# A change to a kernel

A Trainium2 kernel in raw Bass. Each change is traced through the code before it is run; then its result is given, and at the end why.

## The inputs

From the reference program:

~~~python
kernel_name = 'mk_conv_seq_d2_conv_nhwc384_r2_1a9451'
~~~

The reference program's inputs, by name, type and shape:

~~~text
x: float32 [8, 32, 32, 192]
L0_conv_w1: float32 [32, 17, 8, 24, 24, 2]
L0_conv_b1: float32 [32, 17, 8, 24, 2]
L0_conv_norm1_w: float32 [192]
L0_conv_norm1_b: float32 [192]
L0_conv_norm2_w: float32 [192]
L0_conv_norm2_b: float32 [192]
L0_conv_mlp_w1: float32 [192, 768]
L0_conv_mlp_b1: float32 [768]
L0_conv_mlp_w2: float32 [768, 192]
L0_conv_mlp_b2: float32 [192]
L1_conv_norm1_scale: float32 [192]
L1_conv_norm1_bias: float32 [192]
L1_conv_Wu: float32 [192, 192]
L1_conv_bu: float32 [192]
L1_conv_Wg: float32 [192, 192]
L1_conv_bg: float32 [192]
L1_conv_A: float32 [192, 192]
L1_conv_norm2_scale: float32 [192]
L1_conv_norm2_bias: float32 [192]
L1_conv_mlp_w1: float32 [192, 768]
L1_conv_mlp_b1: float32 [768]
L1_conv_mlp_w2: float32 [768, 192]
L1_conv_mlp_b2: float32 [192]
~~~

## The kernel

This version passes the check below. Parts that the changes do not touch are left out, as marked.

~~~python
import itertools
from contextlib import ExitStack
import numpy as np
import concourse.bass as bass
from concourse import mybir
F32 = mybir.dt.float32
F32R = mybir.dt.float32r
ALU = mybir.AluOpType
ACT = mybir.ActivationFunctionType
P = 128
B, H, W, C = 8, 32, 32, 192
WF = W // 2 + 1
NB, BS = 8, 24
HID = 4 * C
TOK = B * H * W
NT = TOK // P
TPB = NT // B
HH = P // W
HALF = C // 2
NH = NB // 2
NG = WF // 2
GT = 4
NGRP = NT // GT
LATE = 4 * TPB
ROWS = P // 2
GTOK = GT * P
MT = HID // P
C1 = C - P
STEPS = 8
RING = 4
# ... lines 31 to 44 left out
    def order(shape, axes):
        return np.arange(P).reshape(shape).transpose(axes).reshape(-1)
# ... lines 47 to 56 left out
    first, nyquist = np.zeros((P, P)), np.zeros((P, 2 * H))
# ... lines 58 to 67 left out
def block_ones():
    s = np.zeros((HALF + NH, 3, NH, B, 2 * H))
    for n in range(NH):
        s[HALF + n, 1, n] = 1
    s = s.reshape(HALF + NH, -1)
    s[0:HALF, 0:NH] = np.kron(np.eye(NH), np.ones((BS, 1)))
    return s.astype(np.float32)
def quarters(tile_, image):
    for e, c in itertools.product(range(2), range(2)):
        yield tile_[ROWS * c:ROWS * (c + 1), e::2, :], image[ROWS * e:ROWS * (e + 1), c ^ e::2, :]
def passed(eng, sem, value):
    if not isinstance(value, int) or value > 0:
        eng.wait_ge(sem, value)
def words(tile_):
    return itertools.cycle([tile_[:, k:k + 1] for k in range(tile_.shape[1])])
def held(nc, dve, scratch, sem, value):
    passed(dve, sem, value)
    nc.vector.memset(next(scratch), 0.0)
def rolled(eng, count, body, head=1, tail=2):
    for i in range(head):
        body(i)
    with eng.Fori(head, count - tail) as i:
        body(i)
    for i in range(count - tail, count):
        body(i)
class Shared:
    def __init__(self, nc, ctx, t):
        sb = lambda name, shape, dt=F32: ctx.enter_context(nc.sbuf_tensor(name, shape, dt))
# ... lines 96 to 101 left out
        self.sem = lambda name: ctx.enter_context(nc.semaphore(name))
# ... lines 103 to 109 left out
        self.a01 = sb("a01", [P, C1])
# ... lines 111 to 119 left out
    def reload(self, sp, slabs):
        x_v = self.t["x"].rearrange("b (t hh) w c -> t (hh w) b c", hh=HH)
        for k in slabs:
            for into, image in quarters(self.X[:, B * k:B * (k + 1), :], x_v[k]):
                sp.dma_start(into, image).then_inc(self.x_back[k // 2], 16)
    def load_table(self, n, func):
        self.nc.scalar.activation(self.tables[:, n:n + 1], self.ident[:, 0:1], func)
# ... lines 127 to 140 left out
    def weights(self, ctx):
        sb = lambda name, shape, dt=F32: ctx.enter_context(self.nc.sbuf_tensor(name, shape, dt))
        self.w1h, self.w1l = sb("w1h", [P, 2, HID], F32R), sb("w1l", [P, 2, HID], F32R)
        self.w2hl = sb("w2hl", [P, MT, 2, C], F32R)
        self.wh, self.wl = (sb(n, [P, SCAN_W], F32R) for n in ("wh", "wl"))
    def mlp_loads(self, pre):
        t = self.t
        raw1 = self.raw[:, 0:2 * HID].rearrange("p (k f) -> p k f", k=2)
        raw2 = self.raw[:, 2 * HID:].rearrange("p (m c) -> p m c", m=MT)
        return [(raw1[:, 0, :], t[pre + "mlp_w1"][0:P]),
                (raw1[0:C1, 1, :], t[pre + "mlp_w1"][P:C]),
                (raw1[C1:P, 1, :], t[pre + "mlp_w1"][P:C]),
                (raw2, t[pre + "mlp_w2"].rearrange("(m p) c -> p m c", p=P))]
    def mlp_splits(self):
        raw1 = self.raw[:, 0:2 * HID].rearrange("p (k f) -> p k f", k=2)
        raw2 = self.raw[:, 2 * HID:].rearrange("p (m c) -> p m c", m=MT)
        return [(raw1[:, 0, :], self.w1h[:, 0, :], self.w1l[:, 0, :]),
                (raw1[:, 1, :], self.w1h[:, 1, :], self.w1l[:, 1, :]),
                (raw2, self.w2hl[:, :, 0, :], self.w2hl[:, :, 1, :])]
# ... lines 160 to 165 left out
        for rows, order, diagonal in ((slice(0, C1), "UG", 0), (slice(C1, P), "GU", 1)):
# ... lines 167 to 173 left out
    def scan_splits(self):
        cuts = [slice(0, SCAN_W // 2), slice(SCAN_W // 2, SCAN_W)]
        return [(self.raw[:, cut], self.wh[:, cut], self.wl[:, cut]) for cut in cuts]
W00, W10 = ({w: slice(2 * P * n + P * k, 2 * P * n + P * (k + 1)) for n, w in enumerate("UGA")} for k in range(2))
# ... lines 178 to 181 left out
SCAN_W = UG11[1].stop
def build(nc, t, out):
    with ExitStack() as ctx:
        sh = Shared(nc, ctx, t)
        F1 = nc.dram_tensor("rows_spectrum", [P, TPB, B * C], F32, kind="Internal").ap()
        fourier(nc, t, sh, sh.XS, F1)
        sh.weights(ctx)
        inverse_rows(nc, t, sh, sh.XS)
        mlp(nc, t, sh, "L0_conv_", "norm2_w", "norm2_b", ACT.Gelu, EPS0, sh.XS, None)
        gated_scan(nc, t, sh)
        mlp(nc, t, sh, "L1_conv_", "norm2_scale", "norm2_bias", ACT.Gelu_apprx_tanh, EPS1, None, out)
def fourier(nc, t, sh, XS, F1):
    X = sh.X
    with ExitStack() as ctx:
        def sb(name, shape, dt=F32):
            return ctx.enter_context(nc.sbuf_tensor(name, shape, dt))
        def sem(name):
            return ctx.enter_context(nc.semaphore(name))
# ... lines 200 to 213 left out
        XT = 3
# ... lines 215 to 219 left out
        S = [spectrum[k][0:HALF + NH, :].rearrange("p (a n b f) -> p a n b f", a=3, n=NH, b=B) for k in range(2)]
        d2 = [sb(f"d2{k}", [P, B, C]) for k in range(2)]
        Y = [sb(f"Y{k}", [P, NH * B, 2, H // 2]) for k in range(2)]
        Z = [sb(f"Z{k}", [P, B, 2, NH, H]) for k in range(2)]
        Zn = sb("Zn", [P, B, NH, H])
        d3 = [sb(f"d3{k}", [P, B * C]) for k in range(2)]
        ps = ctx.enter_context(nc.psum_tensor("psF", [P, 8, 512], F32))
# ... lines 227 to 241 left out
        UNITS, STEP = len(units), 8
        last_of = [2] + [2 * g + 2 for g in range(1, NG)]
        def operations(u, engine):
            halves = 2 if units[u] is None else 1
            return 3 * NH * halves + (NH if u < 2 and engine == "v" else 0)
        spread_by = {e: list(itertools.accumulate(operations(u, e) for u in range(UNITS))) for e in "va"}
        def slots(u):
            if units[u] is None:
                return [(slice(H * s, H * (s + 1)), s) for s in range(2)]
            return [(slice(0, 2 * H), units[u][1])]
        def col_bank(u):
            return 6 if u == 1 else 4
        def scatter(eng, g, k):
            landed = {NG - 2: sh.next_last_in, NG - 1: sh.last_in[k]}.get(g, sh.rows_in[g % 2])
            eng.dma_start(XS[g:P:NG, B * k:B * (k + 1), :].rearrange("p b c -> p (b c)"),
                          d3[g % 2][k:P:TPB, :]).then_inc(landed, 16)
        block = ctx.enter_context(nc.Block())
        @block.sync
        def _(sp):
# ... lines 261 to 268 left out
            def load_piece(u, i):
                r, k, rows = u % RING, i % 2, slice(H // 4 * (i // 2), H // 4 * (i // 2 + 1))
                s, at = (k, WF - 1) if units[u] is None else (units[u][1], 2 * units[u][0] + k)
                into = Wt[r][:, k].rearrange("p h o r -> p h (o r)")
                sp.dma_start(into[0:HALF, rows], w_v[s, at][:, rows]).then_inc(w_in[r], 16)
                if i < 2:
                    sp.dma_start(into[HALF:HALF + NH], b_v[s, at]).then_inc(w_in[r], 16)
# ... lines 276 to 295 left out
            def load(k):
                if k >= XT:
                    pool.wait_ge(normed, TPB // 2 * (k - XT + 1))
                    pool.wait_ge(normed_a, TPB // 2 * (k - XT + 1))
                pool.dma_start(xt[k % XT], x_v[k]).then_inc(x_in[k % XT], 16)
# ... lines 301 to 319 left out
            def root(k):
                act.wait_ge(eps_in, k + 1)
                nc.scalar.activation(sd[k % 2][:, :], mvb[k % 2][:, :, 1], ACT.Sqrt).then_inc(rooted, 1)
            def normalise(k):
                s = k % 2
                act.wait_ge(recip, 2 * k + 2)
                passed(act, rows_done, 4 * (k - 1))
                for b in range(B // 2, B):
                    nc.scalar.activation(xn[s][:, b, :], xt[k % XT][:, b, :], ACT.Identity, bias=shift[s][:, b:b + 1],
                                         scale=rs[s][:, b:b + 1]).then_inc(normed_a, 1)
            def rows_out(k):
                s = k % 2
                for q in range(4):
                    act.wait_ge(rows_done, 4 * k + q + 1)
                    if q == 0:
                        passed(act, f1_out[s], 16 * (k // 2))
                    nc.scalar.activation(d1[s][:, 2 * q:2 * q + 2, :],
                                         ps[:, 4 * s + q, 0:2 * C].rearrange("p (t c) -> p t c", t=2),
                                         ACT.Copy).then_inc(d1_done, 1)
# ... lines 339 to 344 left out
            def spectrum_rows(g):
                act.dma_start(d2[g % 2][:, :, :].rearrange("p b c -> p (b c)"), f1_r[g]).then_inc(d2_in[g % 2], 16)
# ... lines 347 to 351 left out
            def spread(u):
                act.wait_ge(hdft, u + 1)
                if u >= 2:
                    act.wait_ge(mixed, STEP * (u - 1))
                v = ps[0:HALF, col_bank(u) + 1, :].rearrange("p (b r f) -> p r b f", b=B // 2, r=2)
                for cut, of in slots(u):
                    for part, n in itertools.product(range(3), range(NH)):
                        scale = (ngm if part == 0 else gm)[:, of, n:n + 1]
                        nc.scalar.activation(S[u % 2][0:HALF, part, n, B // 2:, cut], v[:, int(part != 1), :, cut], ACT.Copy,
                                             scale=scale).then_inc(spread_a, 1)
            def rectify(u):
                if u >= 2:
                    act.wait_ge(turned, u - 1)
                for q in range(2):
                    act.wait_ge(mixed, STEP * u + STEP // 2 * (q + 1))
                    nc.scalar.activation(
                        Y[u % 2][:, :, :, 8 * q:8 * q + 8].rearrange("p m r h -> p h r m"),
                        ps[:, 2 * (u % 2) + q, :].rearrange("p (h r m) -> p h r m", h=8, r=2), ACT.Relu).then_inc(relu, 1)
            def inverse_out(g, half):
                j = 2 * half + 1
                act.wait_ge(inv_done, 4 * g + j + 1)
                if g >= 2 and half == 0:
                    act.wait_ge(sh.rows_in[g % 2], 16 * TPB * (g // 2))
                nc.scalar.activation(d3[g % 2][:, 384 * j:384 * j + 384], ps[:, 7, 0:384], ACT.Copy).then_inc(d3_a, 1)
# ... lines 376 to 411 left out
            def scales(k):
                s = k % 2
                dve.wait_ge(rooted, k + 1)
                nc.vector.reciprocal(rs[s][:, :], sd[s][:, :]).then_inc(recip, 1)
                dve.wait_ge(recip, 2 * k + 1)
                nc.vector.scalar_tensor_tensor(shift[s][:, :], mvb[s][:, :, 0], -1.0, rs[s][:, :], ALU.mult,
                                               ALU.mult).then_inc(recip, 1)
            def normalise(k):
                s = k % 2
                passed(dve, rows_done, 4 * (k - 1))
                for b in range(B // 2):
                    nc.vector.tensor_scalar(xn[s][:, b, :], xt[k % XT][:, b, :], mvb[s][:, b, 0:1], rs[s][:, b:b + 1],
                                            ALU.subtract, ALU.mult).then_inc(normed, 1)
# ... lines 425 to 454 left out
            def turn(u):
                dve.wait_ge(relu, 2 * (u + 1))
                if units[u] is None:
                    into = Zn[:, :, :, :]
                else:
                    g, s = units[u]
                    passed(dve, inv_done, 4 * (g - 1))
                    into = Z[g % 2][:, :, s, :, :]
                nc.vector.transpose(into.rearrange("p b n o -> p n b o"),
                                    Y[u % 2][:, :, :, :].rearrange("p m r h -> p m (r h)")).then_inc(turned, 1)
            def inverse_out(g, half):
                j = 2 * half
                dve.wait_ge(inv_done, 4 * g + j + 1)
                if g >= 2 and half == 0:
                    dve.wait_ge(sh.rows_in[g % 2], 16 * TPB * (g // 2))
                nc.vector.tensor_copy(d3[g % 2][:, 384 * j:384 * j + 384], ps[:, 6, 0:384]).then_inc(d3_v, 1)
# ... lines 471 to 484 left out
        def _(pe):
            pe.wait_ge(row_table, 16)
            pe.wait_ge(cleared, 1)
            for k in range(TPB):
                s = k % 2
                for q in range(4):
# ... lines 491 to 493 left out
                    pe.matmul(ps[:, 4 * s + q, 0:2 * C], fwd_w[:, :],
                              xn[s][:, 2 * q:2 * q + 2, :].rearrange("p t c -> p (t c)"),
                              start=True, stop=True).then_inc(rows_done, 1)
            def spread_done(u):
                pe.wait_ge(spread_v, spread_by["v"][u])
                pe.wait_ge(spread_a, spread_by["a"][u])
            def columns(u):
# ... lines 501 to 505 left out
                for b in range(B):
# ... lines 507 to 511 left out
                    else:
                        s = units[u][1]
                        mm = pe.matmul(ps[0:HALF, bank, col:col + P], d2[g % 2][:, b, HALF * s:HALF * (s + 1)],
                                       fwd_h0[:, 0:P] if g == 0 else fwd_h[:, :], start=True, stop=True)
                mm.then_inc(hdft, 1)
            def products(u):
# ... lines 518 to 522 left out
                for hl in range(H // 2):
                    q, col = hl // 8, 2 * NH * B * (hl % 8)
                    if hl % 8 == 0 and u >= 2:
                        pe.wait_ge(relu, 2 * (u - 2) + q + 1)
                    for part in range(2):
                        for j in range(4):
                            k, h = j // 2, H // 2 * (j % 2) + hl
                            mm = pe.matmul(ps[H * j:H * j + BS, 2 * (u % 2) + q, col:col + 2 * NH * B],
                                           Wt[r][:, k, h, :, part],
                                           S[u % 2][:, 1 - part:3 - part, :, :, k * H + h].rearrange("p a n b -> p (a n b)"),
                                           start=(part == 0), stop=(part == 1), skip_group_check=True)
                    if hl % 2 == 1:
                        mm.then_inc(mixed, 1)
            def inverse(g, half):
# ... lines 537 to 539 left out
                for j in (2 * half, 2 * half + 1):
                    if g or j >= 2:
                        done = 4 * g + j - 2
                        pe.wait_ge(d3_v if j % 2 == 0 else d3_a, done // 2 + 1)
                    out = ps[:, 6 + j % 2, 0:2 * C]
                    mm = pe.matmul(out, inv_h[:, P if g == 0 else 0:2 * P if g == 0 else P], z[:, 4 * NH * j:4 * NH * (j + 1)],
                                   start=True, stop=(g > 0), skip_group_check=True)
                    if g == 0:
                        for s in range(2):
                            mm = pe.matmul(out.rearrange("p (b s c) -> p b s c", b=2, s=2)[:, :, s],
                                           inv_h[:, (2 + s) * P:(3 + s) * P], Zn[:, 2 * j:2 * j + 2, :, 0:BS],
                                           start=False, stop=True, skip_group_check=True)
                    mm.then_inc(inv_done, 1)
            pe.wait_ge(d1_done, 4 * TPB)
# ... lines 554 to 567 left out
def inverse_rows(nc, t, sh, XS):
    mv = sh.mv
    with ExitStack() as ctx:
        def sb(name, shape, dt=F32):
            return ctx.enter_context(nc.sbuf_tensor(name, shape, dt))
        def sem(name):
            return ctx.enter_context(nc.semaphore(name))
# ... lines 575 to 579 left out
        ps = ctx.enter_context(nc.psum_tensor("psI", [P, 8, 512], F32))
# ... lines 581 to 586 left out
        def _(sp):
            for k in range(TPB):
                sp.wait_ge(sh.last_in[k], 16)
            sh.reload(sp, range(TPB // 2))
        @block.tensor
        def _(pe):
# ... lines 593 to 595 left out
            for k in range(TPB):
                pe.wait_ge(sh.last_in[k], 16)
                passed(pe, xs_done, 4 * (k - 1))
                for m in range(2):
                    for e, c in itertools.product(range(2), range(2)):
                        half = slice(ROWS * e, ROWS * (e + 1))
                        at = B * k + 4 * m + (c ^ e)
                        mm = pe.matmul(ps[ROWS * c:ROWS * (c + 1), 4 * (k % 2) + 2 * m + e, 0:2 * C].rearrange(
                            "p (t c) -> p t c", t=2), inv_w[half, half], XS[half, at:at + 3:2, :],
                            start=True, stop=True, skip_group_check=True)
                    mm.then_inc(rows_done, 1)
        @block.scalar
        def _(act):
            def slab(k):
                for m, e in itertools.product(range(2), range(2)):
                    at = B * k + 4 * m + e
                    act.wait_ge(rows_done, 2 * k + m + 1)
                    nc.scalar.activation(XS[:, at:at + 3:2, :],
                                         ps[:, 4 * (k % 2) + 2 * m + e, 0:2 * C].rearrange("p (t c) -> p t c", t=2),
                                         ACT.Copy).then_inc(xs_done, 1)
            high_parts(nc.scalar, act, splits, sh.raw_in, 16 * len(loads), w_hi)
            for k in range(TPB):
                slab(k)
            sh.load_table(0, ACT.Sqrt)
# ... lines 620 to 638 left out
        def _(pool):
            low_parts(nc, pool, splits, w_hi, w_lo)
def high_parts(scalar, act, splits, loaded, count, done):
    act.wait_ge(loaded, count)
    for raw, hi, lo in splits:
        scalar.activation(hi, raw, ACT.Copy).then_inc(done, 1)
def low_parts(nc, pool, splits, hi_done, lo_done):
    for n, (raw, hi, lo) in enumerate(splits):
        pool.wait_ge(hi_done, n + 1)
        nc.gpsimd.tensor_tensor(lo, raw, hi.bitcast(F32), ALU.subtract).then_inc(lo_done, 1)
def mlp(nc, t, sh, pre, wname, bname, gelu, eps, XS, out):
    X, mv, ident = sh.X, sh.mv, sh.ident
    SRC = X if XS is None else XS
# ... lines 652 to 654 left out
    with ExitStack() as ctx:
        def sb(name, shape, dt=F32):
            return ctx.enter_context(nc.sbuf_tensor(pre + name, shape, dt))
        def sem(name):
            return ctx.enter_context(nc.semaphore(pre + name))
# ... lines 660 to 668 left out
        mvb = sb("mvb", [P, GT, 2])
        late = NT - 4 * GT if XS is None else LATE
        LT = GT
        LG = (NT - late) // LT
        st_x, mv_x = sb("st_x", [P, LT, 6]), sb("mv_x", [P, LT, 2])
        stats_x, aggr_x, filed_x = sem("stats_x"), sem("aggr_x"), sem("filed_x")
        first_tiles, late_tiles = slice(0, late), slice(late, NT)
        scratch = words(sb("scratch", [P, 16]))
        filed = sem("filed")
        ps = ctx.enter_context(nc.psum_tensor(pre + "ps", [P, 8, 512], F32))
        TB, RB, AB = 0, 2, 4
# ... lines 680 to 684 left out
        N = NGRP
        loads, splits = (sh.scan_loads(), sh.scan_splits()) if out is None else ([], [])
        zeroed = sem("zeroed")
        block = ctx.enter_context(nc.Block())
        @block.sync
        def _(sp):
            if XS is not None:
                sh.reload(sp, range(TPB // 2, TPB))
            if loads:
                sp.wait_ge(zeroed, 2)
                for dst, src in loads:
                    sp.dma_start(dst, src).then_inc(loaded, 16)
            if out is not None:
                o_v = out.rearrange("b (t hh) w c -> t (hh w) b c", hh=HH)
                for i in range(N - 1):
# ... lines 700 to 711 left out
        def _(pool):
# ... lines 713 to 715 left out
            def group(i):
                if isinstance(i, int) and i == 0:
                    pool.wait_ge(normed, GT)
                else:
                    pool.wait_ge(h_lo, MT * i)
                for k in range(GT):
                    nc.gpsimd.tensor_tensor(X[:, GT * i + k, :], X[:, GT * i + k, :], b2[:, :],
                                            ALU.add).then_inc(biased if XS is None else based, 1)
                if XS is not None:
                    pool.wait_ge(based, GT * (i + 1))
                    tiles = bass.ds(GT * i, GT)
                    nc.gpsimd.tensor_tensor(X[:, tiles, :], X[:, tiles, :], XS[:, tiles, :], ALU.add).then_inc(biased, GT)
            if XS is not None:
                for back in sh.x_back:
                    pool.wait_ge(back, 8 * 16)
# ... lines 731 to 734 left out
        def _(act):
            def root(n, tiles):
                act.wait_ge(eps_in, n)
                nc.scalar.activation(sd[:, tiles], sd[:, tiles], ACT.Sqrt).then_inc(rooted, 1)
                sh.load_table(n, gelu)
            root(1, first_tiles)
            def channels(i):
                for k in range(2):
                    act.wait_ge(tposed, 2 * i + k + 1)
                    passed(act, t_lo, 2 * (i - 1) + k + 1)
                    rows = P if k == 0 else C1
                    for to in range(0, P, rows):
                        ins = nc.scalar.activation(y[to:to + rows, k, :], ps[0:rows, TB + k, :], ACT.Identity,
                                                   bias=bet[0:rows, k:k + 1], scale=gam[0:rows, k:k + 1])
                    ins.then_inc(y_done, 1)
                for k, dst in enumerate((thi, tst)):
# ... lines 751 to 753 left out
            def hidden(i, m):
                n = MT * i + m
                act.wait_ge(fc1, n + 1)
                passed(act, h_lo, n - 2)
                nc.scalar.activation(hf[:, m % 3, :], ps[:, RB + m % 2, :], gelu,
                                     bias=b1[:, m:m + 1]).then_inc(act1, 1)
            def high(i, m):
                n = MT * i + m
                act.wait_ge(act1, n + 1)
                if m == 0:
                    passed(act, fc2, GT * i)
                nc.scalar.activation(hhi[:, m, :], hf[:, m % 3, :], ACT.Copy).then_inc(h_hi, 1)
            def group(i):
                channels(i)
                for m in range(MT):
                    hidden(i, m)
                    if m:
                        high(i, m - 1)
                high(i, MT - 1)
# ... lines 773 to 780 left out
        def _(dve):
            def add_eps(tiles):
                nc.vector.tensor_scalar(sd[:, tiles], mv[:, tiles, 1], eps, None, ALU.add).then_inc(eps_in, 1)
            def invert(n, tiles):
                dve.wait_ge(rooted, n)
                nc.vector.reciprocal(rs[:, tiles], sd[:, tiles]).then_inc(recip, 1)
                dve.wait_ge(recip, n)
            add_eps(first_tiles)
            invert(1, first_tiles)
            def measure_source(n):
                at = late + LT * n
                for k in range(LT):
                    if k == 0:
                        held(nc, dve, scratch, aggr_x, LT * n)
                    nc.vector.bn_stats(st_x[:, k, :], SRC[:, at + k, :]).then_inc(stats_x, 1)
                passed(dve, filed_x, n)
                held(nc, dve, scratch, stats_x, LT * (n + 1))
                for k in range(LT):
                    nc.vector.bn_aggr(mv_x[:, k, :], st_x[:, k, :]).then_inc(aggr_x, 1)
                dve.wait_ge(aggr_x, LT * (n + 1))
                nc.vector.tensor_scalar(mv[:, bass.ds(at, LT), :], mv_x[:, :, :], 1.0, None, ALU.mult).then_inc(filed_x, 1)
            def normalise(i):
                passed(dve, tposed, 2 * i)
                for k in range(GT):
                    n = GT * i + k
                    nc.vector.tensor_scalar(xn[:, k, :], SRC[:, n, :], mv[:, n, 0:1], rs[:, bass.ds(n, 1)],
                                            ALU.subtract, ALU.mult).then_inc(normed, 1)
            normalise(0)
            def low_channels(i):
                dve.wait_ge(t_hi, 2 * i + 1)
                nc.vector.tensor_tensor(tlo[:, :], y[:, 0, :], thi[:, :].bitcast(F32), ALU.subtract).then_inc(t_lo, 1)
                dve.wait_ge(t_hi, 2 * i + 2)
                nc.vector.tensor_tensor(tst[C1:P, :], y[C1:P, 1, :], tst[C1:P, :].bitcast(F32),
                                        ALU.subtract).then_inc(t_lo, 1)
            def low_hidden(i, m):
                dve.wait_ge(h_hi, MT * i + m + 1)
                nc.vector.tensor_tensor(hlo[:, m, :], hf[:, m % 3, :], hhi[:, m, :].bitcast(F32),
                                        ALU.subtract).then_inc(h_lo, 1)
            def output(i, k):
                n = GT * i + k
                dve.wait_ge(fc2, n + 1)
                dve.wait_ge(biased, n + 1)
                passed(dve, x_done, n - 1)
                nc.vector.tensor_tensor(part[:, k % 2, :], ps[:, AB + k, 0:C], X[:, n, :], ALU.add).then_inc(parted, 1)
                dve.wait_ge(parted, n + 1)
                nc.vector.tensor_tensor(X[:, n, :], ps[:, AB + k, C:2 * C], part[:, k % 2, :],
                                        ALU.add).then_inc(x_done, 1)
            def measure(i, k):
                if out is None:
                    n = GT * i + k
                    if k == 0:
                        passed(dve, aggr, GT * i)
                    held(nc, dve, scratch, x_done, n + 1)
                    nc.vector.bn_stats(st[:, k, :], X[:, n, :]).then_inc(stats, 1)
            def collect(i):
                if out is None:
                    passed(dve, filed, i)
                    held(nc, dve, scratch, stats, GT * (i + 1))
                    for k in range(GT):
                        nc.vector.bn_aggr(mvb[:, k, :], st[:, k, :]).then_inc(aggr, 1)
                    dve.wait_ge(aggr, GT * (i + 1))
                    nc.vector.tensor_scalar(mv[:, bass.ds(GT * i, GT), :], mvb[:, :, :], 1.0, None,
                                            ALU.mult).then_inc(filed, 1)
            def group(i, late_groups=()):
                head = isinstance(i, int) and i == 0
                low_channels(i)
                if not head:
                    output(i - 1, 0)
                    output(i - 1, 1)
                if not (isinstance(i, int) and i == N - 1):
                    normalise(i + 1)
                if not head:
                    output(i - 1, 2)
                for n in late_groups:
                    measure_source(n)
                for m in range(MT):
                    low_hidden(i, m)
                    if not head and m == 0:
                        output(i - 1, 3)
                if not head:
                    for k in range(GT):
                        measure(i - 1, k)
# ... lines 863 to 883 left out
        def _(pe):
            def turn(i):
                passed(pe, y_done, 2 * i)
                for j in range(GT):
                    pe.wait_ge(normed, GT * i + j + 1)
                    for k, (rows, cut) in enumerate(((P, slice(0, P)), (C1, slice(P, C)))):
                        mm = pe.transpose(ps[0:rows, TB + k, P * j:P * j + P], xn[:, j, cut], ident[:, :])
                        if j == GT - 1:
                            mm.then_inc(tposed, 1)
            def first(i):
                for m in range(MT):
                    n = MT * i + m
                    cut = slice(P * m, P * m + P)
                    passed(pe, act1, n - 1)
                    terms = [(w1h[:, 0, cut], thi), (w1l[:, 0, cut], thi), (w1h[:, 1, cut], tst),
# ... lines 899 to 901 left out
                    for q, (w, x) in enumerate(terms):
                        if m == 0 and q == 2:
                            pe.wait_ge(t_lo, 2 * i + 2)
                        mm = pe.matmul(ps[:, RB + m % 2, :], w, x[:, :], start=(q == 0), stop=(q == 4))
                    mm.then_inc(fc1, 1)
            def second(i, by_tile=False):
                passed(pe, x_done, GT * i)
                order = [(m, k) for m in range(MT) for k in range(GT)]
# ... lines 910 to 912 left out
                for m, k in order:
                    if k == 0:
                        pe.wait_ge(h_lo, MT * i + m + 1)
                    cut = slice(P * k, P * k + P)
                    full = (hhi[:, m, cut], w2hl[:, m].rearrange("p a c -> p (a c)"), ps[:, AB + k, 0:2 * C])
                    low = (hlo[:, m, cut], w2hl[:, m, 0, :], ps[:, AB + k, C:2 * C])
                    for n, (x, w, o) in enumerate((full, low) if m == 0 else (low, full)):
                        mm = pe.matmul(o, x, w, start=(m == 0 and n == 0), stop=(m == MT - 1 and n == 1),
                                       skip_group_check=True)
                    if m == MT - 1:
                        mm.then_inc(fc2, 1)
            turn(0)
            first(0)
            def group(i):
                turn(i + 1)
                second(i)
                first(i + 1)
            rolled(pe, N - 1, group, 1, 0)
            second(N - 1, True)
def gated_scan(nc, t, sh):
    X, mv, ident, wh, wl = sh.X, sh.mv, sh.ident, sh.wh, sh.wl
    pre = "L1_conv_"
    gam, bet, bu, bg = (sh.columns[pre + n] for n in ("norm1_scale", "norm1_bias", "bu", "bg"))
    with ExitStack() as ctx:
        def sb(name, shape, dt=F32):
            return ctx.enter_context(nc.sbuf_tensor("sc_" + name, shape, dt))
        def sem(name):
            return ctx.enter_context(nc.semaphore("sc_" + name))
        NP = NT // (4 * GT)
        ST = 2 * GT
# ... lines 943 to 953 left out
        ps = ctx.enter_context(nc.psum_tensor("sc_ps", [P, 8, 512], F32))
# ... lines 955 to 959 left out
        Q = [{n: sem(f"{n}{c}") for n in names} for c in range(2)]
        loads, splits = sh.mlp_loads("L1_conv_"), sh.mlp_splits()
        MM = 3 * (2 + STEPS - 1)
        HL = 3 * (STEPS - 1)
        ROUNDS = [("back", 0, 0), ("back", 0, 1), ("back", 0, 2), ("turn", 1, 0), ("turn", 1, 1), ("back", 0, 3),
                  ("turn", 1, 2), ("back", 1, 0), ("back", 1, 1), ("back", 1, 2), ("back", 1, 3),
                  ("turn", 0, 0), ("turn", 0, 1), ("turn", 0, 2)]
        BRING = {(3, 0): 0, (3, 1): 1, (4, 0): 2}
        NORM0 = {(1, 0): 0, (1, 1): 1, (2, 0): 2, (2, 1): 3}
        NORM1 = {(4, 1): 0, (5, 0): 1, (5, 1): 2, (6, 0): 3}
        LAST_BANKS = [6, 7, 2, 0, 1, 5, 3, 4]
        TILES = (2, 0, 1)
        place = {j: n + 1 for n, j in enumerate(TILES)}
        SUMMED = (1, 3, STEPS - 1)
        LL = 3 + 2 * (STEPS - 2)
        def lows(i, s, j):
            if s == 0:
                return LL * i + place[j]
            return LL * i + 3 + 2 * (s - 1) + (1 if j == 2 else 2)
        def value(c, s):
            return hid[c] if s in SUMMED else prod[c]
# ... lines 981 to 983 left out
        def _(sp):
            for dst, src in loads:
                sp.dma_start(dst, src).then_inc(loaded, 16)
        def column(j):
            return slice(0, 1) if j < 2 else slice(1, 2)
        @block.gpsimd
        def _(pool):
            def low_channels(m, c, tiles=range(3)):
                for j in tiles:
                    pool.wait_ge(y_hi, 3 * m + j + 1)
                    nc.gpsimd.tensor_tensor(ycl[c][:, j, :], y[:, (3 * c + j) % 2, :], ych[c][:, j, :].bitcast(F32),
                                            ALU.subtract).then_inc(y_lo, 1)
            def low(i, c, s):
                q = Q[c]
                for j in (2, 1):
                    pool.wait_ge(q["h_hi"], HL * i + 3 * s + place[j])
                    pool.wait_ge(q["mm"], MM * i + 3 * (s + 2))
                    nc.gpsimd.tensor_tensor(lo[c][:, j, :], value(c, s)[:, j, :], hi[c][:, j, :].bitcast(F32),
                                            ALU.subtract).then_inc(q["h_lo"], 1)
            def pair(i):
                low_channels(2 * i + 1, 1)
                for s in range(1, STEPS - 1):
                    for c in range(2):
                        low(i, c, s)
                        if (s, c) in BRING and not (isinstance(i, int) and i == NP - 1):
                            low_channels(2 * i + 2, 0, [BRING[s, c]])
            low_channels(0, 0)
# ... lines 1011 to 1013 left out
        def _(act):
# ... lines 1015 to 1018 left out
            def normalise(m, quarters=range(GT)):
                for j in quarters:
                    for k in range(2):
                        n = m * ST + GT * k + j
                        for to, fr in ((slice(P * k, P * k + P), slice(0, P)),
                                       (slice(2 * P + C1 * k, 2 * P + C1 * k + C1), slice(P, C))):
                            ins = nc.scalar.activation(xn[:, j, to], X[:, n, fr], ACT.Identity,
                                                       bias=shift[:, bass.ds(n, 1)], scale=rs[:, bass.ds(n, 1)])
                    ins.then_inc(normed, 1)
            def channels(m, c, tiles=range(3)):
                for j in tiles:
                    act.wait_ge(tposed, 3 * m + j + 1)
                    passed(act, y_lo, 3 * m + j - 1)
                    nc.scalar.activation(y[:, (3 * c + j) % 2, :], ps[:, bank_of["turn", c, j], :], ACT.Identity,
                                         bias=bet[:, column(j)], scale=gam[:, column(j)]).then_inc(y_done, 1)
                    act.wait_ge(y_done, 3 * m + j + 1)
                    nc.scalar.activation(ych[c][:, j, :], y[:, (3 * c + j) % 2, :], ACT.Copy).then_inc(y_hi, 1)
            def branch(i, c, w):
                q = Q[c]
                lower, upper = slice(0, C1), slice(C1, P)
                u, g = (prod[c], bu, ACT.Identity), (gate[c], bg, ACT.Sigmoid)
                dst, bias, func = u if w == "U" else g
                base, done = (0, "u_out") if w == "U" else (3, "g_out")
                act.wait_ge(q["mm"], MM * i + base + place[2])
                to = lower if w == "U" else upper
                for (third, by, fn), fr in ((u, to), (g, upper if w == "U" else lower)):
                    ins = nc.scalar.activation(third[to, 2, :], ps[fr, 3 * c + 2, :], fn, bias=by[fr, column(2)])
                ins.then_inc(q[done], 1)
                for j in range(2):
                    act.wait_ge(q["mm"], MM * i + base + place[j])
                    nc.scalar.activation(dst[:, j, :], ps[:, 3 * c + j, :], func,
                                         bias=bias[:, column(j)]).then_inc(q[done], 1)
            def high(i, c, s):
                q = Q[c]
                for j in TILES:
                    if s == 0:
                        act.wait_ge(q["fixed"], 3 * i + place[j])
                        nc.scalar.activation(hi[c][:, j, :], nfix[c][:, j, :], ACT.Copy,
                                             scale=-1.0).then_inc(q["h_hi"], 1)
                    else:
                        act.wait_ge(q["h_done"], HL * i + 3 * (s - 1) + place[j])
                        if j == 2:
                            act.wait_ge(q["mm"], MM * i + 3 * (s + 2))
                        nc.scalar.activation(hi[c][:, j, :], value(c, s)[:, j, :], ACT.Copy).then_inc(q["h_hi"], 1)
            def pair(i):
# ... lines 1064 to 1070 left out
                for s in range(1, STEPS - 1):
                    for c in range(2):
                        high(i, c, s)
                        if isinstance(i, int) and i == NP - 1:
                            continue
                        if (s, c) in NORM0:
# ... lines 1077 to 1087 left out
        def _(dve):
# ... lines 1089 to 1094 left out
            def fix(i, c):
                q = Q[c]
                for j in TILES:
                    dve.wait_ge(q["u_out"], 3 * i + place[j])
                    dve.wait_ge(q["g_out"], 3 * i + place[j])
                    nc.vector.scalar_tensor_tensor(nfix[c][:, j, :], gate[c][:, j, :], 1.0, prod[c][:, j, :],
                                                   ALU.subtract, ALU.mult).then_inc(q["fixed"], 1)
                for j in TILES:
                    dve.wait_ge(q["h_hi"], HL * i + place[j])
                    nc.vector.scalar_tensor_tensor(lo[c][:, j, :], nfix[c][:, j, :], -1.0, hi[c][:, j, :].bitcast(F32),
                                                   ALU.mult, ALU.subtract).then_inc(q["h_lo"], 1)
            def step(i, c, s):
                q = Q[c]
                for j in TILES:
                    dve.wait_ge(q["mm"], MM * i + 3 * (s + 1) + place[j])
                    if j == TILES[0] and s > 1:
                        dve.wait_ge(q["h_lo"], lows(i, s - 1, 1))
                    step_product = nc.vector.tensor_tensor(prod[c][:, j, :], ps[:, 3 * c + j, :], gate[c][:, j, :],
                                                           ALU.mult)
                    if s not in SUMMED:
                        step_product.then_inc(q["h_done"], 1)
                        continue
# ... lines 1117 to 1124 left out
                if s < STEPS - 1:
                    dve.wait_ge(q["h_hi"], HL * i + 3 * s + place[0])
                    nc.vector.tensor_tensor(lo[c][:, 0, :], value(c, s)[:, 0, :], hi[c][:, 0, :].bitcast(F32),
                                            ALU.subtract).then_inc(q["first_lo"], 1)
            def add_back(i, c, k, bank):
                m = 2 * i + c
                dve.wait_ge(turned_back, GT * m + k + 1)
                v = ps[:, bank, 0:3 * P]
                for a, b, part in ((0, P, v[:, 0:2 * P]), (P, C, v[:, 2 * P:])):
                    dst = X[:, bass.ds(m * ST, ST), a:b].rearrange("p (h j) c -> p h j c", h=2)[:, :, k]
                    nc.vector.tensor_tensor(dst, dst, part.rearrange("p (h c) -> p h c", h=2), ALU.add).then_inc(x_done, 1)
            def measure(i, n):
                if n % ST == 0:
                    passed(dve, aggr, 2 * ST * i)
                    held(nc, dve, scratch, x_done, 4 * GT * i + 2 * GT * (n // ST + 1))
                nc.vector.bn_stats(st[:, n, :], X[:, i * 2 * ST + n, :]).then_inc(stats, 1)
            def collect(i):
                passed(dve, filed, i)
                held(nc, dve, scratch, stats, 2 * ST * (i + 1))
                for k in range(2 * ST):
                    nc.vector.bn_aggr(mvb[:, k, :], st[:, k, :]).then_inc(aggr, 1)
                dve.wait_ge(aggr, 2 * ST * (i + 1))
                nc.vector.tensor_scalar(mv[:, bass.ds(i * 2 * ST, 2 * ST), :], mvb[:, :, :], 1.0, None,
                                        ALU.mult).then_inc(filed, 1)
            def pair(i):
                back = not (isinstance(i, int) and i == 0)
                last = isinstance(i, int) and i == NP - 1
                for c in range(2):
                    for k in range(GT):
# ... lines 1154 to 1160 left out
                for s in range(1, STEPS):
                    for c in range(2):
                        if (s, c) != (1, 0):
                            step(i, c, s)
                        n = 2 * (2 * (s - 1) + c - 1)
                        if back and 0 <= n < 2 * ST:
                            measure(i - 1, n)
                            measure(i - 1, n + 1)
                        if back and n == 2 * ST:
                            collect(i - 1)
                        if last and (s, c) == (STEPS - 1, 0):
                            results(0)
            def results(c):
                for k in range(GT):
                    add_back(NP - 1, c, k, LAST_BANKS[GT * c + k])
            for m, j in [(0, j) for j in range(GT - 1)] + [(1, j) for j in range(GT)]:
                if (m, j) == (1, 0):
                    dve.wait_ge(tposed, 3)
                for k in range(2):
                    n = m * ST + GT * k + j
                    for to, fr in ((slice(P * k, P * k + P), slice(0, P)),
                                   (slice(2 * P + C1 * k, 2 * P + C1 * k + C1), slice(P, C))):
                        ins = nc.vector.tensor_scalar(xn[:, j, to], X[:, n, fr], mv[:, n, 0:1], rs[:, n:n + 1],
                                                      ALU.subtract, ALU.mult)
                ins.then_inc(normed_first, 1)
            rolled(dve, NP, pair, 2, 1)
            results(1)
        @block.tensor
        def _(pe):
            def turn(m, c, j):
                for k in range(GT):
                    if j == 0:
                        if isinstance(m, int) and m < 2:
                            if (m, k) == (0, GT - 1):
                                pe.wait_ge(normed, 1)
                            else:
                                pe.wait_ge(normed_first, (GT - 1) * m + k + 1)
                        else:
                            pe.wait_ge(normed, GT * (m - 2) + k + 2)
                    mm = pe.transpose(ps[:, bank_of["turn", c, j], P * k:P * k + P], xn[:, k, P * j:P * j + P], ident[:, :])
                mm.then_inc(tposed, 1)
            def turn_back(i, c, k, bank):
                q = Q[c]
                for j in TILES:
                    if k == 0:
                        pe.wait_ge(q["h_done"], HL * i + 3 * (STEPS - 2) + place[j])
                    mm = pe.transpose(ps[:, bank, P * j:P * j + P], hid[c][:, j, P * k:P * k + P], ident[:, :])
                mm.then_inc(turned_back, 1)
            def bank_free(i, kind, c, j):
                n = ROUNDS.index((kind, c, j)) - 2
                at = i
                if n < 0:
                    n, at = n + len(ROUNDS), i - 1
                k2, c2, j2 = ROUNDS[n]
                if k2 == "back":
                    passed(pe, x_done, 4 * GT * (at - 1) + 2 * (GT * c2 + j2) + 2)
                else:
                    passed(pe, y_done, 3 * (2 * (at + 1 - c2) + c2) + j2 + 1)
            def back_round(i, c, k):
                if not (isinstance(i, int) and i == 0):
                    bank_free(i, "back", c, k)
                    turn_back(i - 1, c, k, bank_of["back", c, k])
            def turn_round(i, c, j):
                bank_free(i, "turn", c, j)
                turn(2 * i + 1 if c else 2 * i + 2, c, j)
            def state_product(c, h, l, whole, high_in, low_in, midway=None):
                bank = [ps[:, 3 * c + j, :] for j in range(3)]
                cols = [W00["A"], W00["A"], A11]
                for j in TILES:
                    high_in(j)
                    for ww in (wh, wl):
                        pe.matmul(bank[j], ww[:, cols[j]], h[:, j, :], start=(ww is wh), stop=False, skip_group_check=True)
                if midway:
                    midway()
                for j in range(2):
                    pe.matmul(bank[2][C1 * j:C1 * (j + 1)], sh.a01[:, :], whole[:, j, :],
                              start=False, stop=False, skip_group_check=True)
                for j in TILES:
                    low_in(j)
                    mm = pe.matmul(bank[j], wh[:, cols[j]], l[:, j, :], start=False, stop=(j == 2), skip_group_check=True)
                    if j == 2:
                        mm.then_inc(Q[c]["mm"], 1)
                for ww, x in ((wh, h), (wl, h), (wh, l)):
                    for j in range(2):
                        rows = slice(C1 * j, C1 * (j + 1))
                        mm = pe.matmul(bank[j], ww[rows, W10["A"]], x[rows, 2, :], start=False, stop=(x is l),
                                       skip_group_check=True)
                        if x is l:
                            mm.then_inc(Q[c]["mm"], 1)
            def product(c, w, h, l, high_in, low_in, midway=None, third_free=None):
                def bank(b):
                    return ps[:, 3 * c + b, :]
                def term(out, ww, rows, cols, x, j, first=False, last=False):
                    return pe.matmul(out, ww[rows, cols], x[rows, j, :], start=first, stop=last, skip_group_check=True)
                every, lower, upper = slice(0, P), slice(0, C1), slice(C1, P)
                if w == "A":
                    from_last, from_first = (every, A11), {0: [A01_LOWER], 1: [A01_UPPER]}
                else:
                    half = 0 if w == "U" else 1
                    from_last = (every, UG11[half])
                    from_first = {half: [UG01[half]], 1 - half: []}
                order = TILES if w == "A" else (0, 1, 2)
                third = False
                for j in order:
                    high_in(j)
                    for ww in (wh, wl):
                        if j < 2:
                            term(bank(j), ww, every, W00[w], h, j, first=(ww is wh))
                    if third_free and (j == 2 or from_first[j]) and not third:
                        third_free()
                    for ww in (wh, wl):
                        if j == 2:
                            term(bank(2), ww, *from_last, h, 2, first=not third)
                            third = True
                        else:
                            for cols in from_first[j]:
                                term(bank(2), ww, every, cols, h, j, first=not third)
                                third = True
                if midway:
                    midway()
                for j in TILES:
                    low_in(j)
                    if j == 2:
                        term(bank(2), wh, *from_last, l, 2)
                        continue
                    term(bank(j), wh, every, W00[w], l, j)
                    for cols in from_first[j]:
                        mm = term(bank(2), wh, every, cols, l, j, last=(j == 1 or not from_first[1]))
                mm.then_inc(Q[c]["mm"], 1)
                for ww, x in ((wh, h), (wl, h), (wh, l)):
                    for j, rows in enumerate((lower, upper)):
                        mm = term(bank(j), ww, rows, W10[w], x, 2, last=(x is l))
                        if x is l:
                            mm.then_inc(Q[c]["mm"], 1)
            def project(i, c, w, midway=None):
                q = Q[c]
                m = 2 * i + c
                def high_in(j):
                    pe.wait_ge(y_hi, 3 * m + j + 1)
                    if j < 2:
                        bank_read(j)
                def bank_read(j):
                    if w == "U":
                        passed(pe, q["h_done"], HL * (i - 1) + 3 * (STEPS - 2) + place[j])
                    else:
                        pe.wait_ge(q["u_out"], 3 * i + place[j])
                def low_in(j):
                    pe.wait_ge(y_lo, 3 * m + j + 1)
                product(c, w, ych[c], ycl[c], high_in, low_in, midway, lambda: bank_read(2))
            def advance(i, c, s):
                q = Q[c]
                last = isinstance(i, int) and (i, c, s) == (NP - 1, 1, STEPS - 1)
                def low_in(j):
                    if j == 0 and s > 1:
                        pe.wait_ge(q["first_lo"], (STEPS - 2) * i + s - 1)
                    else:
                        pe.wait_ge(q["h_lo"], lows(i, s - 1, j))
                def high_in(j):
                    pe.wait_ge(q["h_hi"], HL * i + 3 * (s - 1) + place[j])
                midway = (lambda: last_back(0)) if last else None
                if s == 1:
                    product(c, "A", hi[c], lo[c], high_in, low_in, midway)
                else:
                    state_product(c, hi[c], lo[c], value(c, s - 1), high_in, low_in, midway)
            def last_back(c):
                for k in range(GT):
                    turn_back(NP - 1, c, k, LAST_BANKS[GT * c + k])
            def pair(i):
# ... lines 1329 to 1340 left out
                for s in range(1, STEPS):
                    for c in range(2):
                        advance(i, c, s)
                        if (s, c) == (1, 0):
                            back_round(i, 1, 3)
                        if (s, c) in BRING and not (isinstance(i, int) and i == NP - 1):
                            turn_round(i, 0, BRING[s, c])
            for j in range(3):
# ... lines 1349 to 1353 left out
_OUT = (B, H, W, C)
def kernel(**inputs):
    import concourse.bacc as _bacc
    from concourse.bass_utils import run_bass_kernel_spmd as _run
    nc = _bacc.Bacc("TRN2", target_bir_lowering=False, num_devices=1)
    arrays = {k: np.ascontiguousarray(v) for k, v in inputs.items()}
    arrays |= dict(zip(("fwd_w", "inv_w", "fwd_h", "fwd_h0", "inv_h"), dft_tables()))
    arrays |= {"block_ones": block_ones(), "ident": np.eye(P, dtype=np.float32)}
    t = {k: nc.dram_tensor(f"in_{k}", a.shape, mybir.dt.from_np(a.dtype), kind="ExternalInput").ap()
         for k, a in arrays.items()}
    out = nc.dram_tensor("out_0", _OUT, F32, kind="ExternalOutput").ap()
# ... lines 1365 to 1368 left out
~~~

## The check

Each version is built for the chip and then run in the instruction-level simulator with its race detector on. The run must end, and the outputs must be finite and agree with the reference within bounds. A version can fail by a data race, a semaphore race, a deadlock, NaN or inf, wrong values, a read of memory that it has not written, or a refusal by the build. The simulator fills memory that was never written with NaN and refuses most reads of bytes that still belong to an earlier tile.

## Change 1, to the kernel above

~~~diff
--- before.py
+++ after.py
@@ -1226,27 +1226,47 @@
             def state_product(c, h, l, whole, high_in, low_in, midway=None):
                 bank = [ps[:, 3 * c + j, :] for j in range(3)]
                 cols = [W00["A"], W00["A"], A11]
-                for j in TILES:
-                    high_in(j)
-                    for ww in (wh, wl):
-                        pe.matmul(bank[j], ww[:, cols[j]], h[:, j, :], start=(ww is wh), stop=False, skip_group_check=True)
-                if midway:
-                    midway()
-                for j in range(2):
-                    pe.matmul(bank[2][C1 * j:C1 * (j + 1)], sh.a01[:, :], whole[:, j, :],
-                              start=False, stop=False, skip_group_check=True)
-                for j in TILES:
-                    low_in(j)
-                    mm = pe.matmul(bank[j], wh[:, cols[j]], l[:, j, :], start=False, stop=(j == 2), skip_group_check=True)
-                    if j == 2:
-                        mm.then_inc(Q[c]["mm"], 1)
-                for ww, x in ((wh, h), (wl, h), (wh, l)):
+                done = Q[c]["mm"]
+                def highs(first):
+                    for j in TILES:
+                        high_in(j)
+                        for ww in (wh, wl):
+                            pe.matmul(bank[j], ww[:, cols[j]], h[:, j, :], start=(first and ww is wh), stop=False,
+                                      skip_group_check=True)
+                def lows(last):
+                    for j in TILES:
+                        low_in(j)
+                        mm = pe.matmul(bank[j], wh[:, cols[j]], l[:, j, :], start=False, stop=last, skip_group_check=True)
+                        if last:
+                            mm.then_inc(done, 1)
+                def column_tiles(first):
                     for j in range(2):
-                        rows = slice(C1 * j, C1 * (j + 1))
-                        mm = pe.matmul(bank[j], ww[rows, W10["A"]], x[rows, 2, :], start=False, stop=(x is l),
-                                       skip_group_check=True)
-                        if x is l:
-                            mm.then_inc(Q[c]["mm"], 1)
+                        mm = pe.matmul(bank[2][C1 * j:C1 * (j + 1)], sh.a01[:, :], whole[:, j, :],
+                                       start=first, stop=not first, skip_group_check=True)
+                    if not first:
+                        mm.then_inc(done, 1)
+                def row_tiles(first):
+                    for ww, x in ((wh, h), (wl, h), (wh, l)):
+                        for j in range(2):
+                            rows = slice(C1 * j, C1 * (j + 1))
+                            mm = pe.matmul(bank[j], ww[rows, W10["A"]], x[rows, 2, :], start=(first and x is h and ww is wh),
+                                           stop=(not first and x is l), skip_group_check=True)
+                            if x is l and not first:
+                                mm.then_inc(done, 1)
+                if c == 0:
+                    highs(True)
+                    lows(False)
+                    column_tiles(False)
+                    row_tiles(False)
+                else:
+                    high_in(TILES[-1])
+                    low_in(2)
+                    row_tiles(True)
+                    if midway:
+                        midway()
+                    column_tiles(True)
+                    highs(False)
+                    lows(True)
             def product(c, w, h, l, high_in, low_in, midway=None, third_free=None):
                 def bank(b):
                     return ps[:, 3 * c + b, :]
~~~

### Trace

1. The diff has one hunk, inside `state_product` of `gated_scan`.
 - The inline matmul sequence is split into `highs`, `lows`, `column_tiles` and `row_tiles`.
 - `c == 0` runs highs, lows, columns, rows. `c == 1` runs rows, `midway`, columns, highs, lows.
 - It touches PSUM banks 3c to 3c+2, the operands `hi[c]`, `lo[c]`, `value(c, s-1)`, `sh.a01`, `wh`, `wl`, and the semaphore `Q[c]["mm"]`. No tensor is added.

2. Names. `def lows(last)` reuses the name of the outer `def lows(i, s, j)`. Does `low_in` now call the wrong one? `low_in` is defined in `advance`, which is a sibling of `state_product`. Its `lows(i, s - 1, j)` resolves lexically to the function in `gated_scan`. `state_product` itself calls only the one-argument version. No shadowing reaches `low_in`.

3. Terms. The old code gave bank 0 the products wh·h, wl·h, wh·l plus three row tiles on rows 0:64. Bank 1 had the same with rows 64:128, and bank 2 had wh·h, wl·h, wh·l plus two column tiles. Both new branches call each helper once, so the sums hold the same terms in another order, accumulated in fp32. The values differ by rounding only.

4. Increment count and order. `TILES = (2, 0, 1)`, so consumers expect bank 2 first, then 0, then 1.
 - Chunk 0: `lows(False)` increments nothing. `column_tiles(False)` increments once after the j=1 half of bank 2. `row_tiles(False)` increments on `x is l` for j=0, then j=1. That is three, in the order 2, 0, 1.
 - Chunk 1: `row_tiles(True)` and `column_tiles(True)` increment nothing. `lows(True)` increments for 2, 0, 1.
 - With i=0, s=2, mm goes from 9 to 12, and `step` waits on 10, 11, 12. With s=7 it goes from 24 to 27, and MM = 3·(2+7) = 27. The counts match.

5. Is each bank final at its increment? Chunk 0: after the column increment only rows remain, and these write banks 0 and 1. The row increment for bank 0 is followed only by the write to bank 1. Chunk 1: after the j=2 low, only banks 0 and 1 are written, and after the j=0 low only bank 1. The increment on the second column tile covers the first because the Trainium skill's TensorE page says matmuls start and complete in program order. DVE therefore reads a bank that PE no longer writes in that step.

6. Start flags, chunk 0: `highs(True)` has start on `ww is wh` for each of three banks over all 128 partitions; everything later has start False. Chunk 1: `row_tiles(True)` starts at j=0 on bank 0 and j=1 on bank 1, only for `x is h and ww is wh`. The `wl` and `l` tiles accumulate. Each row tile contracts 64 rows but outputs all 128 partitions, so the whole bank is begun.

7. Bank 2 in chunk 1 is begun by two half writes, each with start True: partitions 0:64, then 64:128. Does the second start erase the first half? The Trainium skill's PSUM page says a starting matmul clears the bank's bits only in the 32-partition quadrants it writes. The halves occupy quadrants 0–1 and 2–3, which are disjoint. The data stays, and both halves are marked over all 512 columns. The following `highs(False)` accumulates onto both. Stop flags also close: chunk 0 stops in columns and rows, chunk 1 in `lows(True)`.

8. Operand readiness in chunk 1. Rows read `h[:, 2]` and `l[:, 2]`. `high_in(TILES[-1])` is `high_in(1)`, which waits `h_hi >= HL*i + 3*(s-1) + 3`, so all three high parts are written. `low_in(2)` waits for the j=2 low part written by Pool. Columns read `whole[:, 0]` and `whole[:, 1]`. ACT raised each h_hi only after `h_done`, so DVE's writes of the whole state precede it. `lows(True)` calls `low_in(j)` before each low, including `first_lo` for j=0.

9. Are banks 3, 4, 5 free when chunk 1 starts with rows? DVE reads all three in `step(i, 1, s-1)` before its three h_done increments. The h_hi value just waited on follows all of these. This is stronger than the former per-tile wait, so bank 3 or 4 cannot be overwritten early.

10. Could operands be overwritten too early?
 - `prod[c]` is `whole` for s=3, 5, 6, 7; `step` rewrites `prod[:, 2]`, `[:, 0]`, `[:, 1]` only after successive mm increments. In chunk 0 the first increment is on the last column tile; in chunk 1 the columns lie before it. The `whole` reads are thus over.
 - Pool writes lo after `3*(s+2)`, which is the third increment. ACT waits on the same count for j=2 before its j=0 and j=1 writes of `hi`, and DVE's write of `lo[:, 0]` waits for that h_hi. In both branches the third increment sits on the last matmul, so no operand read is outstanding.

11. Row and column tiles sharing banks. Row tile 0 always writes bank 0 and row tile 1 always bank 1, so different row tiles do not meet in one bank. The two column tiles share bank 2 on disjoint partitions, which the Trainium skill's PSUM page allows. Later full-array matmuls need every row group.

12. `midway` moved to after the rows. It is set only for `(NP-1, 1, 7)`, so dropping its call in chunk 0 loses nothing. `last_back(0)` writes banks 6, 7, 2, 0, none of which belong to chunk 1. It waits for h_done of chunk 0's step 7, after which banks 2 and 0 have been read. PE has now waited for all of h_hi for step 6 plus one h_lo, at least what it waited for before the move, so reuse of 6 and 7 is no earlier relative to its waits.

13. Deadlock. Chunk 0's first increment now follows all lows. For s=2 it needs `first_lo` from DVE `step(0, 1)` and h_lo from Pool `low(0, 1)`, both issued before anything that needs advance(0, 2). Pool's `low_channels` at (3, 0) waits for a turn PE issues right after advance(0, 3), whose own low inputs are `low(0, 2)`, already ahead of it in the Pool queue. In the last pair, `midway` waits on DVE `step(0, 7)`, which needs only advance(0, 7). The entry waits need ACT and Pool work of chunk 1 step 6, which follows DVE `step(1, 6)`, earlier than `step(0, 7)`. No cycle appears.

14. Weighing. The missing lines of `step` and `pair` hide details but not the mm counts used above. Operands and shapes are the old ones; the flags, the order, and the places of the waits and increments change. The riskiest new access is the split start of bank 5 by two fp32 column tiles, closed by `start=first` on disjoint quadrants. The next is the early row read of `l[:, 2]`, closed by `low_in(2)`. The forecast is that the version passes.

Verdict before the run: it passes the check (chance of passing: 88 in 100).

### Result

The version passed the check. It also gave the right result on a Trainium2 chip.

## Why change 1 passed

A near version failed with a data race:

~~~text
PsumBankConflict: PSUM bank conflict (core 0): PE WRITE(sc_ps) and the earlier DVE READ(sc_ps) both use PSUM bank 3, partitions 0-31, and nothing orders them: the earlier instruction is DVE instruction #1248 and engine PE is only synchronized with DVE instructions through #1247.
Prior Instruction I-7294 : DVE TensorTensor wait:S[sc_mm1]>=8 out=[dt.float32@XS_set+7680:[[12288, 128], [1, 512]]] in=[dt.float32@sc_ps_set+1536:[[4096, 128], [1, 512]], dt.float32@XS_set+1536:[[12288, 128], [1, 512]]] op=AluOpType.mult  update:S[sc_mult1]++1
[cut]
~~~

From that version to this one:

~~~diff
--- before.py
+++ after.py
@@ -1260,10 +1260,9 @@
                     row_tiles(False)
                 else:
-                    high_in(2)
+                    high_in(TILES[-1])
                     low_in(2)
                     row_tiles(True)
                     if midway:
                         midway()
-                    high_in(1)
                     column_tiles(True)
                     highs(False)
~~~

The fragile place is `row_tiles(True)` in chunk 1. It now comes first and starts banks 3 and 4, which DVE read in the previous step. `high_in(TILES[-1])` keeps it right: `TILES = (2, 0, 1)`, so it waits for `h_hi` at place 3. ACT raises that only after the `h_done` counts of tiles 2, 0 and 1 (for the summed steps 1 and 3 the increments stand in left-out lines).

The near version waited with `high_in(2)`, place 1, so only tile 2 was covered, while the row tiles write the banks of tiles 0 and 1. Its `high_in(1)` came after `row_tiles(True)`.

The message fits. The DVE read waits `sc_mm1>=8`, which is 3·(1+1)+2: `step(0, 1, 1)`, tile 0, bank 3. PE was synchronized only through #1247, one instruction short of that read. The PE write is not identified; it is likely the first row tile of `advance(0, 1, 2)`.

The deciding rule is in the message, and the Trainium skill's PSUM page agrees: two engines may not use one bank and quadrant at once. The former code protected bank 3 with the `high_in(j)` before each tile's first write.

The trace in hindsight. Step 9 decided it: it asked whether banks 3 to 5 were free and closed on the `h_hi` wait, the very wait the near version lacked before its row tiles. It leaned on left-out lines for `h_done` in the summed steps.

Step 13 is false in "which needs only advance(0,7)": `step` with s=7 also has `dve.wait_ge(q["h_lo"], lows(i, s - 1, 1))`. The conclusion survives, because `advance(0,7)` waits for the same count in `low_in(1)`.

The counts 9 to 12, 24 to 27 and MM = 27 recompute. The simulator pass settles the doubts on order and deadlock for that run; the right result on the chip supports the split start of bank 5 there.

To carry over. When a reordering makes other matmuls the first writers of PSUM banks, check that the wait before them covers the last reader of each bank they write, not just the tile whose operand they load.
